# A change to a kernel

A Trainium2 kernel in raw Bass. Each change is traced through the code before it is run; then its result is given, and at the end why.

## The inputs

From the reference program:

~~~python
kernel_name = 'mk_audio_tower_d2_tok_audfeat512_r4_ba6bd4'
~~~

The reference program's inputs, by name, type and shape:

~~~text
x: float32 [16, 375, 128]
L0_tok_W: float32 [128, 640]
L0_tok_b: float32 [128]
L0_attn_Wq: float32 [512, 128]
L0_attn_Wk: float32 [512, 128]
L0_attn_Wv: float32 [512, 128]
L0_attn_Wo: float32 [128, 512]
L0_ffn_Ws: float32 [128, 8]
L0_ffn_bs: float32 [8]
L0_ffn_W1: float32 [8, 128, 512]
L0_ffn_b1: float32 [8, 512]
L0_ffn_W2: float32 [8, 512, 128]
L0_ffn_b2: float32 [8, 128]
L1_attn_W_qkv: float32 [128, 384]
L1_attn_b_qkv: float32 [384]
L1_attn_W_proj: float32 [128, 128]
L1_attn_b_proj: float32 [128]
L1_ffn_ln_g: float32 [128]
L1_ffn_ln_b: float32 [128]
L1_ffn_Wq: float32 [128, 128]
L1_ffn_Wk: float32 [128, 128]
L1_ffn_Wv: float32 [128, 128]
L1_ffn_Wo: float32 [128, 128]
L1_ffn_qn_g: float32 [64]
L1_ffn_kn_g: float32 [64]
L1_ffn_gate_W: float32 [128, 8]
L1_ffn_gate_b: float32 [8]
L1_ffn_W1: float32 [8, 128, 512]
L1_ffn_b1: float32 [8, 512]
L1_ffn_W2: float32 [8, 512, 128]
L1_ffn_b2: float32 [8, 128]
~~~

## The kernel

This version passes the check below. Parts that the changes do not touch are left out, as marked.

~~~python
from contextlib import ExitStack
import numpy as np
import concourse.bass as bass
from concourse import mybir
F32 = mybir.dt.float32
BF16 = mybir.dt.bfloat16
F16 = mybir.dt.float16
I32 = mybir.dt.int32
ALU = mybir.AluOpType
ACT = mybir.ActivationFunctionType
AX = mybir.AxisListType.X
P = 128
B, T_IN, C = 16, 375, 128
TAPS = 5
T = T_IN - TAPS + 1
NT = -(-T // P)
TP = NT * P
# ... lines 18 to 21 left out
E, FF = 8, 512
FC = FF // P
# ... lines 24 to 68 left out
    before = (row[:, None] < row[None, :]).astype(np.float32)
# ... lines 70 to 83 left out
COUNT_A = dict(scattered=16 * NT, spread_ready=2, rstd_ready=2, x_loaded=16, tdnn_psum=1, h0T_ready=1, h0_psum=1, h_ready=1, hn_ready=2, hnT_psum=2, hnT_hi=2, hnT_lo=2, qk_psum=H0,
# ... lines 85 to 96 left out
def attention0():
    where, pieces = {}, []
    for i in range(H0 + 1):
        if i < H0:
            for t in range(NT):
                where["s", i, t] = len(pieces)
                before = (len(pieces) - where["s", i - 1, t],) if i else (len(pieces) + 1,)
                pieces.append((before, (("PE", .33), ("ACT", .49))))
        if i:
            where["p", i - 1] = len(pieces)
            before = (len(pieces) - where["s", i - 1, NT - 1],) + ((len(pieces) - where["p", i - 2],) if i > 1 else ())
            pieces.append((before, (("PE", 1.86), ("ACT", 1.0))))
            where["q", i - 1] = len(pieces)
            pieces.append(((1,), (("SP", .05), ("X", 2.2))))
    return pieces
def attention1():
    where, pieces = {}, []
    for t in range(NQ + 1):
        if t < NQ:
            where["s", t] = len(pieces)
            before = (len(pieces) - where["s", t - 2],) if t >= 2 else (len(pieces) + 1,)
            pieces.append((before, (("PE", .9), ("ACT", .6))))
        if t:
# ... lines 120 to 122 left out
            pieces.append((before, (("PE", 1.3),) + whole))
# ... lines 124 to 158 left out
def plan(names, count, slots):
    pieces = [p for name in names for p in WORK[name]]
    program = {}
    for k, (_, chain) in enumerate(pieces):
        for i, (engine, us) in enumerate(chain):
            if engine != "X":
                program.setdefault(engine, []).append((k, i, us))
    free, idle = {e: 0.0 for e in program}, []
    order = {e: [] for e in program}
    at = {(r, e): 0 for r in range(count) for e in program}
    done, ended = {}, {}
    def ready(r, k, i):
# ... lines 171 to 173 left out
        if r >= slots:
            first.append(ended.get((r - slots, len(pieces) - 1)))
        return None if None in first else max(first, default=0.0)
    while True:
# ... lines 178 to 194 left out
        if e == "PE":
            idle.append(when - free[e])
        end = free[e] = when + us
        order[e].append(r)
# ... lines 199 to 211 left out
def in_order(engine, stages, runs, names, order, idle=None, fill=None):
# ... lines 213 to 230 left out
def tower(nc, w, out):
    with ExitStack() as ctx:
# ... lines 233 to 239 left out
        bank = ctx.enter_context(nc.psum_tensor("bank", [P, 8, 512], F32))
# ... lines 241 to 244 left out
        yT_hi_all, yT_lo_all = dram("yT_hi_all", [B, P, T], F16), dram("yT_lo_all", [B, P, T], F16)
        gateT_all = dram("gateT_all", [B, E, T])
        PLAIN = ["c_rows", "c_heads", "c_heads_hi", "c_sel0", "c_part", "c_ident", "c_rank", "lng", "lnb", "qkg", "m1_b1", "m1_b2",
                 "tokW", "tokb", "Wo", "Wq1", "Wk1", "Wv1", "Wp1", "Wqkv2", "Wo2", "c_live", "c_part16", "c_first", "c_deep", "c_upto", "c_spread", "c_count"]
        MASKS = {"c_band_q": ("bandq", BF16), "c_band_k": ("bandk", BF16), "c_later_q": ("laterq", BF16),
                 "c_later_k": ("laterk", BF16), "c_before": ("before", F16), "c_pick": ("pick", F16)}
        res = {n: sb(n, list(w[n].shape)) for n in PLAIN}
        mask = {n: sb(MASKS[n][0], list(w[n].shape), MASKS[n][1]) for n in MASKS}
        SPLIT = ["Wq", "Wk", "Wv", "m0_Wg", "m1_Wg"]
        hi = {n: sb(n + "_hi", list(w[n].shape), F16) for n in SPLIT}
        lo = {n: sb(n + "_lo", list(w[n].shape), F16) for n in SPLIT}
        BIAS = ["m0_bg", "m1_bg", "bqk1", "bv1", "bp1", "m0_b12"]
        bias = {n: sb(n, list(w[n].shape), F16) for n in BIAS}
        ident = res["c_ident"]
        identb = sb("identb", [P, P], BF16)
        ones = sb("ones", [P, TP], F16)
        ones_all = ones[:, 0:P]
        up_hi, up_lo = sb("up_hi", [P, E, FF], F16), sb("up_lo", [P, E, FF], F16)
        down = sb("down", [P, E, FC, C])
        expert_loaded, up_made = signal("expert_loaded"), signal("up_made")
        h_all = sb("h_all", [P, B, NT, C])
        bias_hi = {n: h_all[0:w[n].shape[0], B - 1 - i, :, :].rearrange("p t c -> p (t c)").bitcast(F16)[:, 0:w[n].shape[1]]
# ... lines 267 to 272 left out
        ARENA = 9072
        SIGNALS = max(len(COUNT_A), len(COUNT_C))
        for q in SLOTS:
# ... lines 276 to 282 left out
            slots.append(z)
# ... lines 284 to 295 left out
            z.hT_hi, z.hT_lo = (z.hT[:, TP // 2 * i:TP // 2 * i + TP // 2].bitcast(F16) for i in range(2))
# ... lines 297 to 300 left out
            z.KB = own("KB", [D0 + H0 + 1, H0, TP], F16)
# ... lines 302 to 306 left out
            z.one = own("one", [P, NT, E], F16)
            z.gT = own("gT", [E, TP])
            arena = own("arena", [P, ARENA])
            z.arena = arena
            class Carver:
                at = 0
            def carve(words, dt, pattern, parts=P, **sizes):
                v = arena[0:parts, Carver.at:Carver.at + words]
# ... lines 315 to 318 left out
            z.QS = carve(hw, F16, "p (a n) -> p a n", a=H0)
            z.QB = carve(hw, F16, "p (a n) -> p a n", a=H0)
            z.KS = carve(hw, F16, "p (a n) -> p a n", a=H0)
# ... lines 322 to 330 left out
            Carver.at = 0
            z.q1_hi = carve(TP * G1 // 2, F16, "p (g n) -> p g n", g=G1)
            z.q1_st = carve(TP * G1 // 2, F16, "p (g n) -> p g n", g=G1)
            z.q1_m = z.q1_st
            z.qz_hi = carve(TP * G1 * J1 // 2, F16, "p (g j n) -> p g j n", g=G1, j=J1)
            z.qz_st = carve(TP * G1 * J1 // 2, F16, "p (g j n) -> p g j n", g=G1, j=J1)
            z.qz_m = z.qz_hi
            ring_at = Carver.at
            z.P1 = carve(NQ * H1 * QT, F32, "p (t a n) -> p t a n", t=NQ, a=H1)
            z.k1_d = arena[:, ring_at:ring_at + G1 * TP].rearrange("p (g n) -> p g n", g=G1)
            z.Mexp = arena[:, ring_at + G1 * TP:ring_at + G1 * TP + NT * G1 * P]\
                .rearrange("p (t g n) -> p t g n", t=NT, g=G1)
            z.V1 = carve(NQ * H1 * (D1 + 1), F32, "p (t a d) -> p t a d", t=NQ, a=H1)
            z.k1_hi, z.k1_lo = (carve(G1 * (HALF + TP + HALF) // 2, F16, "p (g n) -> p g n", g=G1) for _ in range(2))
            z.O1 = [x.rearrange("p (t n) -> p t n", t=NT) for x in (z.hn[0:QT].rearrange("p t c -> p (t c)"), z.h0T[0:QT, :])]
            z.O1T = arena[:, 0:TP]
            z.y_hi, z.y_lo = (carve(TP // 2, F16, "p n -> p n") for _ in range(2))
            Carver.at = 3 * hw
            z.sq = carve(NT * 2 * C, F32, "p (t c) -> p t c", t=NT)
            z.qk = carve(NT * 2 * C, F32, "p (t a d) -> p t a d", t=NT, a=4)
        class Rows:
            IN, OUT = 4, 4
            at = 0
        def rows_carve(words, dt, pattern, **sizes):
            v = slots[0].arena[:, Rows.at:Rows.at + words]
            Rows.at += words
            assert Rows.at <= ARENA
            return (v if dt == F32 else v.bitcast(dt)).rearrange(pattern, **sizes)
        Rows.x = rows_carve(Rows.IN * C, F32, "p (b n) -> p b n", b=Rows.IN)
        Rows.y = rows_carve(Rows.OUT * C, F32, "p (b n) -> p b n", b=Rows.OUT)
        Rows.xT_hi, Rows.xT_lo = (rows_carve(P, F16, "p (b n) -> p b n", b=2) for _ in range(2))
        Rows.hid = rows_carve(2 * FF, F32, "p (b n) -> p b n", b=2)
        Rows.hidT = rows_carve(2 * FF, F32, "p (b c n) -> p b c n", b=2, c=FC)
        Rows.zeros = rows_carve(C, F32, "p n -> p n")
        class Table:
            at = 0
        def table(parts, shape, dt=F32):
            n = int(np.prod(shape))
            v = slots[1].arena[0:parts, Table.at:Table.at + n]
            Table.at += n
            v = v if dt == F32 else v.bitcast(dt)
            return v if len(shape) == 1 else v.rearrange("p (a b) -> p a b", a=shape[0])
        Table.count, Table.tiles, Table.skip = (table(P, [E]) for _ in range(3))
        Table.over = table(P, [E, DEEP])
        Table.beyond, Table.back = table(P, [B * NT, E]), table(P, [B * NT])
        Table.end, Table.sums = table(1, [E]), table(1, [E, E])
        Table.past, Table.skipped = table(1, [ROUTED, E]), table(1, [ROUTED, E])
# ... lines 378 to 384 stand in the diff
        assert numbers == list(experts_range)
        rows_loaded = [signal(f"rows_loaded{b}") for b in range(Rows.IN)]
        rows_stored = [signal(f"rows_stored{b}") for b in range(Rows.OUT)]
        class Dense:
            pass
        halves = []
        for q in SLOTS:
            d = Dense()
            halves.append(d)
            at = 0
            arena = slots[q].arena
            d.gateB = arena[:, at:at + E * T].rearrange("p (e n) -> p e n", e=E)
# ... lines 397 to 402 stand in the diff
            at += 2 * T
            d.gateT = arena[0:E, at:at + T]
            at += T
            assert at <= ARENA
        for d in halves:
            q = halves.index(d)
            d.y_loaded, d.gateB_loaded, d.gateT_loaded = (signal(f"{n}_loaded{q}") for n in ("yT", "gateB", "gateT"))
        def flat(x):
            k = len(x.shape)
            return x if k == 2 else x.rearrange({3: "p a b -> p (a b)", 4: "p a b c -> p (a b c)"}[k])
        AREA = ARENA // 2
        rounds, room = [[]], AREA
        for n in SPLIT + BIAS + list(MASKS):
            words = int(np.prod(w[n].shape[1:]))
            if words > room:
                rounds.append([])
                room = AREA
            r = len(rounds) - 1
            at = AREA * (r // 2 % 2) + AREA - room
            rounds[-1].append((n, slots[r % 2].arena[0:w[n].shape[0], at:at + words]))
            room -= words
        assert len(rounds) <= 2
        landed = [signal(f"round{r}_landed") for r in range(len(rounds))]
        FIRST = ["tokW", "tokb", "c_ident"]
        LATER = [n for n in PLAIN if n not in FIRST]
        first_loaded, zeros_ready, constants_ready = (signal(n) for n in ("first_loaded", "zeros_ready", "constants_ready"))
        def load_constants(sp):
            for r, what in enumerate(rounds):
                for n, land in what:
                    sp.dma_start(land, flat(w[n])).then_inc(landed[r], 16)
            for n in LATER[0::2]:
                sp.dma_start(res[n][:], w[n]).then_inc(load, 16)
        def load_and_cast_constants(act):
            for n in FIRST:
                act.dma_start(res[n][:], w[n]).then_inc(first_loaded, 16)
            for z in slots:
                act.dma_start(z.xf, w["x"][z.q]).then_inc(first_loaded, 16)
            for n in LATER[1::2]:
                act.dma_start(res[n][:], w[n]).then_inc(load, 16)
            for r, what in enumerate(rounds):
                act.wait_ge(landed[r], 16 * len(what))
                for n, land in what:
                    to = hi[n][:] if n in SPLIT else bias_hi[n] if n in BIAS else mask[n][:]
                    nc.scalar.activation(flat(to), land, ACT.Copy).then_inc(hi_made, 1)
            act.wait_ge(first_loaded, 16 * (len(FIRST) + 2))
        def make_constants(dve):
            v = nc.vector
            for z in slots:
                v.memset(z.h0T[:, T:], 0.0).then_inc(zeros_ready, 1)
            v.memset(ones[:], 1.0)
            v.memset(power[:], -0.5)
            for z in slots:
                v.memset(z.V[:, :, :, D0:2 * D0], 1.0)
                v.memset(z.Mx[:, H0 * NT:], -1.0)
            dve.wait_ge(load, 16 * len(LATER))
            made = 0
            for r, what in enumerate(rounds):
                for n, land in what:
                    made += 1
                    dve.wait_ge(hi_made, made)
                    if n in SPLIT:
                        v.tensor_tensor(flat(lo[n][:]), land, flat(hi[n][:]), ALU.subtract)
                    elif n in BIAS:
                        own_part = res["c_part16" if n == "m0_b12" else "c_part"]
                        v.scalar_tensor_tensor(bias[n][:], bias_hi[n], own_part[:, 0:1], land, ALU.mult, ALU.add)
            dve.wait_ge(first_loaded, 16 * (len(FIRST) + 2))
            v.tensor_copy(filled[:], res["c_first"][:])
            for z in slots:
                for at, n, rows in ((0, T, res["c_sel0"][:, 0:H0]), (T, TP - T, res["c_sel0"][:, H0:])):
                    v.tensor_copy(z.KB[D0:, :, at:at + n], rows.unsqueeze(2).to_broadcast([H0 + 1, H0, n]))
            v.tensor_copy(identb[:], ident[:]).then_inc(constants_ready, 1)
        def tile(t):
            return slice(P * t, P * (t + 1))
        def tiles(x):
            return x.rearrange("p (t c) -> p t c", t=NT)
        def per_tile(x):
            return x[:].unsqueeze(2).to_broadcast([P, NT, E])
        INNER = slice(HALF, HALF + TP)
        def half_of(odd):
            return slice(D0 * odd, D0 * odd + D0)
        def sum_rows(pair):
            return (slice(0, 4 * EARLY), pair) if pair < EARLY else (slice(32, 36), 0)
        ROOT = D0 ** -0.5
        M_ROW = 16
        def runs_of(count, banks):
            for z in slots:
                z.count, z.b = count, banks * z.q
                z.s = dict(zip([*count, "vector_step"][1:], z.signals))
                z.steps[0] = 0
            return [slots[seq % 2](seq // 2, seq) for seq in range(B)]
        def next_phase():
            nc.all_engine_barrier()
            for z in slots:
# ... lines 496 to 501 stand in the diff
            if step == 0:
                g.dma_start(flat(down[:]), flat(w[f"m{f}_W1"])).then_inc(expert_loaded, 16)
            elif e < E:
                made = 2 * (E * f + e)
                if e == 0:
                    pool.wait_ge(expert_loaded, 32 * f + 16)
                land = flat(down[:]).rearrange("p (e n) -> p e n", e=E)[:, e, :]
                g.tensor_copy(up_hi[:, e, :], land).then_inc(up_made, 1)
                pool.wait_ge(up_made, made + 1)
# ... lines 511 to 517 stand in the diff
            @block.sync
            def _(sp):
                load_constants(sp)
                def tdnn(z):
                    if z.seq + 2 < B:
                        sp.wait_ge(z.s["tdnn_psum"], z.at("tdnn_psum", 1))
                        sp.dma_start(z.xf, w["x"][z.seq + 2]).then_inc(z.s["x_loaded"], 16)
                    yield
                def qkv(z):
                    for i in range(H0):
                        if i % 2:
                            sp.wait_ge(z.s["qk_hi"], z.at("qk_hi", 2 * i + 2))
                            sp.dma_start(z.KS[D0:, i - 1:i + 1, :], z.KS[0:D0, i - 1:i + 1, :])\
                                .then_inc(z.s["k_copied"], 16)
                        else:
                            sp.wait_ge(z.s["qk_hi"], z.at("qk_hi", 2 * i + 2))
                            sp.dma_start(z.QB[0:D0, i:i + 2, :], z.QS[0:D0, i:i + 2, :]).then_inc(z.s["q_copied"], 16)
                        yield
                def heads(z):
                    s = z.s
                    for hd in range(H0):
                        pair, odd = divmod(hd, 2)
                        rows, i = sum_rows(pair)
                        at = rows.start + 4 * i + 2 * odd
                        row = D0 * (1 - odd)
                        sp.wait_ge(s["sums_ready"], z.at("sums_ready", hd + 1))
                        sp.dma_start(z.sums[at:at + 2, :], z.own_sums[row:row + 1, pair % 2, :].rearrange("o (c n) -> o c n", c=2))\
                            .then_inc(s[f"sums_loaded{hd % 4}"], 16)
                        yield
                stages = {"tdnn": tdnn, "qkv": qkv, "heads": heads}
                in_order("SP", stages, runs, ATTENTION0, order)
            @block.tensor
            def _(pe):
                mm, tr = nc.tensor.matmul, nc.tensor.transpose
                def mm3(to, a, b, start=True, stop=True):
                    mm(to, a[0], b[0], start=start, stop=False)
                    mm(to, a[0], b[1], start=False, stop=False)
                    return mm(to, a[1], b[0], start=False, stop=stop)
                made = []
                def keep_busy(z, b):
                    for _ in range(min(int(z.idle / .45), 8) if made else 0):
                        mm(bank[:, z.b + b, 0:NQ * QT], identb[:], flat(mask["c_band_k"][:]), start=True, stop=True)
                def weights(n, at):
                    return hi[n][at], lo[n][at]
                def tdnn(z):
                    s = z.s
                    if z.k:
                        pe.wait_ge(s["x_loaded"], z.at("x_loaded", 0))
# ... lines 566 to 568 left out
                    for k in range(TAPS):
                        i = mm(bank[:, z.b, 0:T], res["tokW"][:, k, :], z.xf[:, k:k + T], start=k == 0, stop=k == TAPS - 1)
# ... lines 571 to 577 left out
                def norm(k):
                    def stage(z):
                        if k == 0:
                            pe.wait_ge(z.s["h_ready"], z.at("h_ready", 1))
# ... lines 582 to 592 left out
                def qkv(z):
                    s = z.s
                    keep_busy(z, 3)
                    if not made:
                        pe.wait_ge(constants_ready, 1)
                        made.append(z)
# ... lines 599 to 657 left out
                def out0(z):
                    s = z.s
                    def spread(c):
                        rows, i = sum_rows(c)
                        for half in range(2):
                            n = mm(bank[:, z.b + c % 3, TC * half:TC * half + TC], res["c_spread"][rows, i, half, :],
                                   z.parts[rows, :], start=True, stop=True)
                        n.then_inc(s["spread_psum"], 1)
                    def project(c):
                        pe.wait_ge(s["o_norm"], z.at("o_norm", c + 1))
                        for t in range(NT):
                            at = slice(P * t, P * t + ROWS[t])
                            n = mm(bank[0:ROWS[t], z.b + 3, tile(t)], z.U[:, c, at], res["Wo"][:, c, :], start=c == 0 and t == 0,
# ... lines 671 to 687 left out
                def route(z):
# ... lines 689 to 700 left out
                    mm(place, mask["c_before"][:], flat(z.one[:]), start=True, stop=True)
# ... lines 702 to 712 left out
            def _(act):
                fn = nc.scalar.activation
                load_and_cast_constants(act)
                def tdnn(z):
                    act.wait_ge(z.s["tdnn_psum"], z.at("tdnn_psum", 1))
                    fn(z.h0T[:, 0:T], bank[:, z.b, 0:T], ACT.Relu, bias=res["tokb"][:, 0:1]).then_inc(z.s["h0T_ready"], 1)
                    yield
                    act.wait_ge(z.s["h0_psum"], z.at("h0_psum", 1))
                    fn(z.h[:], tiles(bank[:, z.b + 1, 0:TP]), ACT.Copy).then_inc(z.s["h_ready"], 1)
# ... lines 722 to 776 left out
            def _(dve):
# ... lines 778 to 785 left out
                def lower(to, x, high):
                    return v.tensor_tensor(to, x, high, ALU.subtract)
                def add_to_h(z, b):
                    for some, n in ((slice(0, NT - 1), P), (slice(NT - 1, NT), LAST)):
                        i = v.tensor_tensor(z.h[0:n, some, :], tiles(bank[0:n, z.b + b, 0:TP])[:, some, :], z.h[0:n, some, :], ALU.add)
                    link(z, i)
                def norm(k):
                    def stage(z):
                        if k == 0:
                            dve.wait_ge(z.s["h_ready"], z.at("h_ready", 1))
# ... lines 796 to 806 left out
                        for t in range(NT):
                            i = v.tensor_scalar(z.hn[:, t, :], z.h[:, t, :], z.mv[:, t, 0:1], z.rstd[:, t:t + 1],
                                                ALU.subtract, ALU.mult)
# ... lines 810 to 858 left out
                def route(z):
# ... lines 860 to 863 left out
                    v.tensor_tensor(z.lm[:], lg, per_tile(z.gm), ALU.subtract).then_inc(s["logits_shift"], 1)
                    dve.wait_ge(s["logits_shift"], z.at("logits_shift", 1))
                    link(z, v.scalar_tensor_tensor(z.ga[:], z.lm[:], 0.0, res["c_rank"][:], ALU.is_equal, ALU.mult))
                    link(z, v.tensor_reduce(z.gb[:], z.ga[:], AX, ALU.max))
                    link(z, v.tensor_tensor(z.ga[:], z.ga[:], per_tile(z.gb), ALU.is_equal))
                    v.tensor_tensor(z.one[:], z.ga[:], per_tile(res["c_live"]), ALU.mult).then_inc(s["chosen"], 1)
# ... lines 870 to 884 left out
            def _(pool):
# ... lines 886 to 889 left out
                def norm(k):
                    def stage(z):
                        root(z, k, NT)
                        if k == 0:
                            expert_weights(pool, 0, z.seq)
# ... lines 895 to 905 left out
                pool.wait_ge(expert_loaded, 32)
        next_phase()
        with nc.Block() as block:
            s = experts
            @block.vector
            def _(dve):
# ... lines 912 to 922 left out
                v.memset(Rows.zeros, 0.0).then_inc(s["zeros_set"], 1)
                t = Table
                link(v.tensor_copy(t.tail, filled[0:1, :]))
                link(v.tensor_tensor(t.count, filled[:], res["c_first"][:], ALU.subtract))
                link(v.tensor_tensor(t.over, t.count.unsqueeze(2).to_broadcast([P, E, DEEP]),
                                     res["c_deep"][:].unsqueeze(1).to_broadcast([P, E, DEEP]), ALU.is_gt))
                link(v.tensor_reduce(t.tiles, t.over, AX, ALU.add))
                link(v.tensor_tensor(t.sums, res["c_upto"][:], t.tiles[0:1, :].unsqueeze(1).to_broadcast([1, E, E]), ALU.mult))
                link(v.tensor_reduce(t.end, t.sums, AX, ALU.add))
                link(v.tensor_tensor(t.past, res["c_count"][:].unsqueeze(2).to_broadcast([1, ROUTED, E]),
# ... lines 933 to 939 left out
                link(v.scalar_tensor_tensor(t.where, res["c_count"][:], float(P), t.where, ALU.mult, ALU.add))
                v.tensor_copy(t.row, t.where).then_inc(s["tables_ready"], 1)
                place = place_all[:].rearrange("p b t -> p (b t)")
                link(v.scalar_tensor_tensor(t.beyond, place.unsqueeze(2).to_broadcast([P, B * NT, E]), float(-CAP),
                                            res["c_first"][:].unsqueeze(1).to_broadcast([P, B * NT, E]), ALU.add, ALU.is_ge))
                link(v.tensor_tensor(t.beyond, t.beyond, t.skip.unsqueeze(1).to_broadcast([P, B * NT, E]), ALU.mult))
                link(v.tensor_reduce(t.back, t.beyond, AX, ALU.add))
                link(v.tensor_tensor(place_i[:].rearrange("p b t -> p (b t)"), place, t.back, ALU.subtract))
                for j in range(-2, ROUTED + 1):
                    i = j + 2
                    if 0 <= i < ROUTED:
                        dve.wait_ge(s["rowsT_hi"], i + 1)
                        v.tensor_tensor(Rows.xT_lo[:, i % 2, :], bank[:, i % 2, 0:P], Rows.xT_hi[:, i % 2, :], ALU.subtract)\
                            .then_inc(s["rowsT_lo"], 1)
                    i = j
                    if 0 <= i < ROUTED:
                        dve.wait_ge(s["hidT_psum"], i + 1)
                        v.tensor_copy(flat(Rows.hidT[:, i % 2, :, :]), bank[:, 4 + i % 2, :]).then_inc(s["hidT_ready"], 1)
                    i = j - 1
                    if 0 <= i < ROUTED:
                        dve.wait_ge(s["down_psum"], i + 1)
                        if i >= Rows.OUT:
                            dve.wait_ge(rows_stored[i % Rows.OUT], 16 * (i // Rows.OUT))
                        v.tensor_copy(Rows.y[:, i % Rows.OUT, :], bank[:, 6 + i % 2, 0:C]).then_inc(s["down_ready"], 1)
            @block.sync
            def _(sp):
                sp.wait_ge(s["zeros_set"], 1)
# ... lines 967 to 975 left out
                for j in range(-Rows.IN, ROUTED + 1):
# ... lines 977 to 983 left out
                    if 0 <= i < ROUTED:
                        sp.wait_ge(s["down_ready"], i + 1)
# ... lines 986 to 990 left out
            def _(pe):
# ... lines 992 to 998 left out
                for j in range(-2, ROUTED + 1):
# ... lines 1000 to 1004 left out
                    if 0 <= i < ROUTED:
# ... lines 1006 to 1012 left out
                        mm(to, of_expert(mask["c_pick"], e), bias["m0_b12"][:, 0:FF], start=False, stop=True)\
                            .then_inc(s["hid_psum"], 1)
                    i = j
                    if 0 <= i < ROUTED:
                        pe.wait_ge(s["gelu_done"], i + 1)
                        for c in range(FC):
                            n = tr(bank[:, 4 + i % 2, tile(c)], Rows.hid[:, i % 2, tile(c)], ident[:])
                        n.then_inc(s["hidT_psum"], 1)
                    i = j - 1
                    if 0 <= i < ROUTED:
                        pe.wait_ge(s["hidT_ready"], i + 1)
                        if i >= 2:
                            pe.wait_ge(s["down_ready"], i - 1)
                        e, to = chosen.pop(i), bank[:, 6 + i % 2, 0:C]
                        mm(to, of_expert(mask["c_pick"], e), bias["m0_b12"][:, FF:FF + C], start=True, stop=False)
                        for c in range(FC):
                            n = mm(to, Rows.hidT[:, i % 2, c, :], of_expert(down[:, :, c, :], e), start=False,
                                   stop=c == FC - 1)
                        n.then_inc(s["down_psum"], 1)
            @block.scalar
            def _(act):
# ... lines 1034 to 1038 left out
                for j in range(-2, ROUTED):
# ... lines 1040 to 1044 left out
                    if 0 <= i < ROUTED:
                        act.wait_ge(s["hid_psum"], i + 1)
                        fn(Rows.hid[:, i % 2, :], bank[:, 2 + i % 2, :], ACT.Gelu).then_inc(s["gelu_done"], 1)
# ... lines 1048 to 1050 left out
        with nc.Block() as block:
# ... lines 1052 to 1076 left out
            def _(pe):
# ... lines 1078 to 1082 left out
                def keep_busy(z):
                    for _ in range(min(int(z.idle / .45), 8)):
                        mm(bank[:, 6, 0:NQ * QT], identb[:], flat(mask["c_band_k"][:]), start=True, stop=True)
# ... lines 1086 to 1098 left out
                def bproj(z):
                    s = z.s
                    x = await_hnT(z, 0)
                    for i in range(4):
# ... lines 1103 to 1107 left out
                        mm(bank[:, z.b + i % 3, 0:TP], res["Wq1" if i < G1 else "Wk1"][:, g, :], x, start=False, stop=True)\
                            .then_inc(s["qk_psum"], 1)
                        yield
                    for i in range(2):
                        pe.wait_ge(s["qk_hi"], z.at("qk_hi", i + 2))
                        pe.wait_ge(s["qk_lo"], z.at("qk_lo", i + 2))
                        for u in range(3):
# ... lines 1115 to 1117 left out
                            n = mm(to, z.hT[:, QT * t:QT * t + P], res["Wv1"][:], start=False, stop=True)
# ... lines 1119 to 1148 left out
                def bheads(z):
                    s = z.s
                    pe.wait_ge(s["bq2_ready"], z.at("bq2_ready", 1))
                    for t in range(NQ + 1):
                        if t < NQ:
# ... lines 1154 to 1157 left out
                            keys, queries = slice(QT * t, QT * t + P), slice(QT * t, QT * t + QT)
                            for g in range(G1):
                                at = slice(QT * J1 * g, QT * J1 * (g + 1))
# ... lines 1161 to 1176 left out
                def bout(z):
# ... lines 1178 to 1184 left out
                    for t in range(NT):
                        mm(bank[:, z.b + 1, tile(t)], ones[:, 0:P], bias["bp1"][:], start=True, stop=False)
                        i = mm(bank[:, z.b + 1, tile(t)], z.O1T[:, tile(t)], res["Wp1"][:], start=False, stop=True)
                    i.then_inc(s["attn_psum"], 1)
                    yield
                def cproj(z):
                    s = z.s
                    x = await_hnT(z, 1)
                    for t in range(NT):
                        mm(bank[:, z.b + t, 0:3 * C], x[:, tile(t)], res["Wqkv2"][:], start=True, stop=True)\
# ... lines 1195 to 1248 left out
                def cout(z):
# ... lines 1250 to 1256 left out
                    mm(bank[:, z.b + 1, 0:TP], res["Wo2"][:], z.OT, start=True, stop=True).then_inc(s["y_psum"], 1)
# ... lines 1258 to 1277 left out
            def _(act):
# ... lines 1279 to 1285 left out
                def bproj(z):
# ... lines 1287 to 1292 left out
                    for j in range(J1):
                        fn(z.qz_hi[:, :, j, :], z.q1_hi[:], ACT.Copy, scale=res["c_heads_hi"][:, j:j + 1])\
# ... lines 1295 to 1360 left out
            def _(dve):
# ... lines 1362 to 1366 left out
                def lower(to, x, high):
                    return v.tensor_tensor(to, x, high, ALU.subtract)
# ... lines 1369 to 1376 left out
                def norm(k):
                    def stage(z):
# ... lines 1379 to 1385 left out
                        if k == 1:
                            for t in range(NT):
                                i = v.scalar_tensor_tensor(z.hn[:, t, :], z.h[:, t, :], z.mv[:, t, 0:1], res["lng"][:],
                                                           ALU.subtract, ALU.mult)
# ... lines 1390 to 1392 left out
                        for t in range(NT):
                            if k == 0:
                                i = v.tensor_scalar(z.hn[:, t, :], z.h[:, t, :], z.mv[:, t, 0:1], z.rstd[:, t:t + 1],
                                                    ALU.subtract, ALU.mult)
                            else:
                                i = v.scalar_tensor_tensor(z.hn[:, t, :], z.hn[:, t, :], z.rstd[:, t:t + 1],
                                                           res["lnb"][:], ALU.mult, ALU.add)
# ... lines 1400 to 1402 left out
                def bproj(z):
                    s = z.s
                    rows = res["c_rows"]
# ... lines 1406 to 1416 left out
                    for j in range(J1):
                        i = v.tensor_scalar(z.qz_st[:, :, j, :], z.q1_st[:], res["c_heads"][:, j:j + 1], None, ALU.mult)
                    i.then_inc(s["bqz_ready"], 1)
                    yield
                def bmax(z):
# ... lines 1422 to 1434 left out
                    link(z, v.scalar_tensor_tensor(z.q1_m[:], z.q1_hi[:], res["c_rows"][:, 1:2],
                                                   bank[:, z.b:z.b + G1, 0:TP], ALU.mult, ALU.subtract))
                    for j in range(J1):
                        i = v.tensor_scalar(z.qz_m[:, :, j, :], z.q1_m[:], res["c_heads"][:, j:j + 1], None, ALU.mult)
# ... lines 1439 to 1453 left out
                def cproj(z):
                    s = z.s
                    for t in range(NT):
                        dve.wait_ge(s["v_ready"], z.at("v_ready", MID["v_ready"] + t + 1))
                        i = v.tensor_tensor(z.qk[:, t, :, :], bank[:, z.b + t, 0:2 * C].rearrange("p (a d) -> p a d", a=4),
                                            res["qkg"][:], ALU.mult)
# ... lines 1460 to 1489 left out
                        yield
                def cout(z):
                    dve.wait_ge(z.s["y_hi"], z.at("y_hi", 1))
                    lower(z.y_lo, bank[:, z.b + 1, 0:TP], z.y_hi).then_inc(z.s["y_lo"], 1)
                    yield
                def combine(z):
                    dve.wait_ge(z.gathered, z.at("gathered", 16 * NT))
                    for t in range(NT):
                        n = ROWS[t]
                        i = v.scalar_tensor_tensor(z.h[0:n, t, :], z.rows_in[0:n, t, :], top_all[0:n, z.seq, t:t + 1],
                                                   z.h[0:n, t, :], ALU.mult, ALU.add)
                    i.then_inc(z.s["combined"], 1)
                    dve.wait_ge(z.s["combined"], z.at("combined", 1))
                    yield
                def cgate(z):
                    s = z.s
                    dve.wait_ge(s["logits_psum"], z.at("logits_psum", 1))
                    lg = bank[:, z.b + 2, 0:NT * E].rearrange("p (t e) -> p t e", t=NT)
                    link(z, v.tensor_reduce(z.gm[:], lg, AX, ALU.max))
                    v.tensor_tensor(z.lm[:], lg, per_tile(z.gm), ALU.subtract).then_inc(s["logits_shift"], 1)
                    yield
                    dve.wait_ge(s["gate_exp"], z.at("gate_exp", 1))
                    link(z, v.tensor_reduce(z.gs[:], z.ge[:], AX, ALU.add))
                    link(z, v.reciprocal(z.gr[:], z.gs[:]))
                    v.tensor_tensor(z.gate[:], z.ge[:], per_tile(z.gr), ALU.mult).then_inc(s["gate_ready"], 1)
                    yield
                stages = {"combine": combine, "norm2": norm(0), "norm3": norm(1), "bproj": bproj, "bmax": bmax, "bheads": bheads, "bout": bout, "cproj": cproj, "cmax": cmax, "cheads": cheads, "cout": cout, "cgate": cgate}
                in_order("DVE", stages, runs, LAYER1, order)
            @block.gpsimd
            def _(pool):
                g = nc.gpsimd
                def combine(z):
                    if z.k:
                        pool.wait_ge(z.s["combined"], z.at("combined", 0))
                    for t in range(NT):
                        g.indirect_dma_start(
                            out=z.rows_in[0:ROWS[t], t, :], out_offset=None, in_=sorted_y,
                            in_offset=bass.IndirectOffsetOnAxis(ap=place_i[0:ROWS[t], z.seq, t:t + 1], axis=0))\
                            .then_inc(z.gathered, 16)
                    yield
                def bproj(z):
                    pool.wait_ge(z.s["hn_ready"], z.at("hn_ready", 1))
                    for x in (z.k1_hi, z.k1_lo):
                        g.memset(x[:, :, 0:HALF], 0.0)
                        g.memset(x[:, :, HALF + TP:], 0.0)
                    g.memset(z.V1[:, :, :, D1:], 1.0)
                    g.memset(z.Mexp[:], 0.0).then_inc(z.s["margins_set"], 1)
                    yield
# ... lines 1538 to 1548 stand in the diff
                    root(z, 2, 4 * NT)
# ... lines 1550 to 1556 stand in the diff
            N = B * E
            def hid_bank(n, c):
                return bank[:, c, 0:T]
            @block.sync
            def _(sp):
                def fetch(seq):
                    d = halves[seq % 2]
                    if seq >= 2:
                        sp.wait_ge(s["hid_psum"], FC * E * (seq - 1))
                    sp.dma_start(d.yT_hi, yT_hi_all[seq]).then_inc(d.y_loaded, 16)
                    sp.dma_start(d.yT_lo, yT_lo_all[seq]).then_inc(d.y_loaded, 16)
                    if seq >= 2:
                        sp.wait_ge(s["gated"], E * (seq - 1))
                    sp.dma_start(flat(d.gateB), gateT_all[seq].rearrange("e n -> (e n)").partition_broadcast(P))\
                        .then_inc(d.gateB_loaded, 16)
                    if seq >= 2:
                        sp.wait_ge(s["out_psum"], seq - 1)
                    sp.dma_start(d.gateT, gateT_all[seq]).then_inc(d.gateT_loaded, 16)
                def store(seq):
                    sp.wait_ge(s["h_ready"], seq + 1)
                    for t in range(NT):
                        sp.dma_start(out[seq, P * t:P * t + ROWS[t], :], h_all[0:ROWS[t], seq, t, :]).then_inc(s["h_stored"], 16)
                fetch(0)
                fetch(1)
                for seq in range(B):
                    store(seq)
                    if seq + 2 < B:
                        fetch(seq + 2)
                sp.wait_ge(s["h_stored"], 16 * NT * B)
            @block.tensor
            def _(pe):
                mm = nc.tensor.matmul
                def up(n):
                    seq, e = divmod(n, E)
                    d = halves[seq % 2]
                    if e == 0:
                        pe.wait_ge(d.y_loaded, 32 * (seq // 2 + 1))
                    for c in range(FC):
                        if n:
                            pe.wait_ge(s["gelu_done"], FC * (n - 1) + c + 1)
                        to = hid_bank(n, c)
                        mm(to, up_hi[:, e, tile(c)], d.yT_hi, start=True, stop=False)
                        mm(to, up_hi[:, e, tile(c)], d.yT_lo, start=False, stop=False)
                        mm(to, up_lo[:, e, tile(c)], d.yT_hi, start=False, stop=True).then_inc(s["hid_psum"], 1)
                def down_to(n):
                    e = n % E
# ... lines 1603 to 1611 stand in the diff
                    pe.wait_ge(d.gateT_loaded, 16 * (seq // 2 + 1))
                    pe.wait_ge(s["summed"], E * (seq + 1))
                    if seq >= 2:
                        pe.wait_ge(s["h_ready"], seq - 1)
                    for t in range(NT):
                        to = bank[0:ROWS[t], 6 + seq % 2, tile(t)]
                        at = slice(P * t, P * t + ROWS[t])
                        mm(to, d.gateT[:, at], res["m1_b2"][:], start=True, stop=False)
                        i = mm(to, d.acc[:, at], ident[:], start=False, stop=True)
                    i.then_inc(s["out_psum"], 1)
                LAG = 3
                for n in range(N + LAG):
                    if n < N:
                        up(n)
                    if 1 <= n <= N:
                        down_to(n - 1)
                    if n >= E + LAG - 1 and (n - LAG + 1) % E == 0:
                        rows_out((n - LAG + 1) // E - 1)
            @block.scalar
            def _(act):
                for n in range(N):
                    seq, e = divmod(n, E)
# ... lines 1634 to 1641 stand in the diff
            def _(dve):
                v = nc.vector
                def add_rows(seq):
                    dve.wait_ge(s["out_psum"], seq + 1)
                    for t in range(NT):
                        n = ROWS[t]
                        i = v.tensor_tensor(h_all[0:n, seq, t, :], bank[0:n, 6 + seq % 2, tile(t)], h_all[0:n, seq, t, :],
# ... lines 1649 to 1656 stand in the diff
                        dve.wait_ge(s["down_psum"], n + 1)
                        if n >= 2:
                            dve.wait_ge(s["summed"], n - 1)
                        v.tensor_tensor(halves[n % 2].gated, bank[:, 4 + n % 2, 0:T], halves[seq % 2].gateB[:, e, :], ALU.mult)\
                            .then_inc(s["gated"], 1)
                    if n >= E + LAG - 1 and (n - LAG + 1) % E == 0:
                        add_rows((n - LAG + 1) // E - 1)
            @block.gpsimd
            def _(pool):
                g = nc.gpsimd
                for n in range(N):
                    seq, e = divmod(n, E)
                    d = halves[seq % 2]
                    pool.wait_ge(s["gated"], n + 1)
                    if e == 0:
                        if seq >= 2:
                            pool.wait_ge(s["out_psum"], seq - 1)
                        g.tensor_copy(d.acc, halves[n % 2].gated).then_inc(s["summed"], 1)
                    else:
                        pool.wait_ge(s["summed"], n)
                        g.tensor_tensor(d.acc, d.acc, halves[n % 2].gated, ALU.add).then_inc(s["summed"], 1)
        nc.all_engine_barrier()
def layout(i):
    f = {k: np.asarray(v) for k, v in i.items()}
    a = np.ascontiguousarray
    def rows_of(b, n):
        r = np.zeros((P,) + b.shape[1:], np.float32)
        r[:n * len(b)] = np.tile(b, (n, 1))
        return r
    def twice(b):
        return rows_of(b.reshape(1, -1), 2)
    def chunks(m, n):
        return a(m.reshape(n, P, m.shape[-1]).transpose(1, 0, 2))
    w = {"x": a(f["x"].transpose(0, 2, 1)),
         "tokW": chunks(f["L0_tok_W"].T, TAPS), "tokb": a(f["L0_tok_b"].reshape(P, 1)),
         "Wq": a(f["L0_attn_Wq"].T), "Wk": a(f["L0_attn_Wk"].T), "Wv": a(f["L0_attn_Wv"].T),
         "Wo": chunks(f["L0_attn_Wo"].T, 4)}
    for pre, src, wg, bg in (("m0_", "L0_ffn_", "Ws", "bs"), ("m1_", "L1_ffn_", "gate_W", "gate_b")):
        w[pre + "Wg"] = a(f[src + wg])
        w[pre + "bg"] = twice(f[src + bg])
        w[pre + "W1"] = a(f[src + "W1"].transpose(1, 0, 2))
        w[pre + "b1"] = a(f[src + "b1"].reshape(E, FC, P).transpose(2, 0, 1))
        w[pre + "W2"] = a(f[src + "W2"].reshape(E, FC, P, C).transpose(2, 0, 1, 3))
        w[pre + "b2"] = a(f[src + "b2"])
    w["m0_b12"] = rows_of(np.concatenate([f["L0_ffn_b1"], f["L0_ffn_b2"]], 1), 2)
    del w["m0_b1"], w["m0_b2"]
    wqkv, bqkv = f["L1_attn_W_qkv"], f["L1_attn_b_qkv"]
    bias = np.zeros((2, G1 * P), np.float32)
# ... lines 1705 to 1732 left out
~~~

## The check

Each version is built for the chip and then run in the instruction-level simulator with its race detector on. The run must end, and the outputs must be finite and agree with the reference within bounds. A version can fail by a data race, a semaphore race, a deadlock, NaN or inf, wrong values, a read of memory that it has not written, or a refusal by the build. The simulator fills memory that was never written with NaN and refuses most reads of bytes that still belong to an earlier tile. The race detector takes semaphore waits and drains, with what follows from them, as order. Queue order serves between TensorE's matmuls and transposes, except in the row-tile case below; on another engine it does not order a compute instruction's write after an earlier compute instruction's read, whatever the distance. It also counts as data races, when nothing orders them, two engines on one PSUM bank and 32-partition quadrant, reads included; two matmuls from different row tiles of one tiling mode into one bank and quadrant; and two Pool instructions in which different Q7 cores both read or both write the same 16 partitions, the cores being counted from each operand's start partition. A wait on an engine's compute instruction covers its earlier compute instructions. Most reads of SBUF or PSUM bytes last written under another tensor's name are refused, padding included.

## Change 1, to the kernel above

~~~diff
--- before.py
+++ after.py
@@ -378,7 +378,7 @@
         Table.which, Table.where = table(1, [ROUTED]), table(1, [ROUTED])
         Table.expert, Table.row, Table.tail = table(1, [ROUTED], I32), table(1, [ROUTED], I32), table(1, [E], I32)
         experts = {n: signal("experts_" + n) for n in """tables_ready tails_zeroed rowsT_psum rowsT_hi rowsT_lo
-            hid_psum gelu_done hidT_psum hidT_ready down_psum down_ready zeros_set gated summed out_psum h_ready
+            hid_psum gelu_done hid_hi hid_lo hidT_psum hidT_ready down_psum down_ready zeros_set gated summed out_psum h_ready
             h_stored""".split()}
         numbers = [x.num for x in experts.values()]
         experts_range = range(numbers[0], numbers[-1] + 1)
@@ -397,6 +397,9 @@
             at += E * T
             d.hid = arena[:, at:at + FC * T].rearrange("p (c n) -> p c n", c=FC)
             at += FC * T
+            d.hid_hi, d.hid_lo = (arena[:, a:a + FC * TP // 2].bitcast(F16).rearrange("p (c n) -> p c n", c=FC)[:, :, 0:T]
+                                  for a in (at, at + FC * TP // 2))
+            at += FC * TP
             d.yT_hi, d.yT_lo = (arena[:, a:a + TP // 2].bitcast(F16)[:, 0:T] for a in (at, at + TP // 2))
             at += TP
             d.gated, d.acc = arena[:, at:at + T], arena[:, at + T:at + 2 * T]
@@ -496,6 +499,8 @@
                 nc.gpsimd.sem_clear(z.sem_range)
             nc.gpsimd.sem_clear(experts_range)
             nc.all_engine_barrier()
+        down_hi, down_lo = (down[:, E // 2 * i:E // 2 * i + E // 2, :, :].rearrange("p e c n -> p (e c n)").bitcast(F16)
+                            .rearrange("p (e c n) -> p e c n", e=E, c=FC) for i in range(2))
         def expert_weights(pool, f, step):
             g = nc.gpsimd
             e = step - 1
@@ -511,7 +516,21 @@
                 g.tensor_tensor(up_lo[:, e, :], land, up_hi[:, e, :], ALU.subtract).then_inc(up_made, 1)
             elif e == E:
                 pool.wait_ge(up_made, 2 * E * (f + 1))
-                g.dma_start(flat(down[:]), flat(w[f"m{f}_W2"])).then_inc(expert_loaded, 16)
+                if f == 0:
+                    g.dma_start(flat(down[:]), flat(w["m0_W2"])).then_inc(expert_loaded, 16)
+                else:
+                    g.dma_start(flat(res["Wo"][:]), flat(w["m1_W2"][:, 0])).then_inc(expert_loaded, 16)
+            elif f == 1 and e <= 2 * E:
+                e -= E + 1
+                land = flat(res["Wo"][:])
+                made = 4 * E + 2 * e
+                pool.wait_ge(expert_loaded, 64 + 16 * e)
+                g.tensor_copy(flat(down_hi[:, e]), land).then_inc(up_made, 1)
+                pool.wait_ge(up_made, made + 1)
+                g.tensor_tensor(flat(down_lo[:, e]), land, flat(down_hi[:, e]), ALU.subtract).then_inc(up_made, 1)
+                if e + 1 < E:
+                    pool.wait_ge(up_made, made + 2)
+                    g.dma_start(land, flat(w["m1_W2"][:, e + 1])).then_inc(expert_loaded, 16)
         runs = runs_of(COUNT_A, 4)
         order, idle = plan(ATTENTION0, B, len(slots))
         with nc.Block() as block:
@@ -1538,11 +1557,12 @@
                 def root(z, k, n):
                     pool.wait_ge(z.s["spread_ready"], z.at("spread_ready", k + 1))
                     g.tensor_tensor(z.rstd[:, 0:n], z.ve[:, 0:n], power[:, 0:n], ALU.pow).then_inc(z.s["rstd_ready"], 1)
+                rooted = []
                 def norm(k):
                     def stage(z):
                         root(z, k, NT)
-                        if k == 0:
-                            expert_weights(pool, 1, z.seq)
+                        expert_weights(pool, 1, len(rooted))
+                        rooted.append((z.seq, k))
                         yield
                     return stage
                 def cproj(z):
@@ -1550,7 +1570,7 @@
                     yield
                 stages = {"combine": combine, "norm2": norm(0), "norm3": norm(1), "bproj": bproj, "cproj": cproj}
                 in_order("POOL", stages, runs, LAYER1, order)
-                pool.wait_ge(expert_loaded, 64)
+                pool.wait_ge(up_made, 6 * E)
         next_phase()
         with nc.Block() as block:
             s = experts
@@ -1603,9 +1623,13 @@
                     d = halves[n % 2]
                     if n >= 2:
                         pe.wait_ge(s["gated"], n - 1)
+                    to = bank[:, 4 + n % 2, 0:T]
                     for c in range(FC):
-                        pe.wait_ge(s["gelu_done"], FC * n + c + 1)
-                        i = mm(bank[:, 4 + n % 2, 0:T], down[:, e, c, :], d.hid[:, c, :], start=c == 0, stop=c == FC - 1)
+                        pe.wait_ge(s["hid_hi"], 2 * n + c // 2 + 1)
+                        mm(to, down_hi[:, e, c, :], d.hid_hi[:, c, :], start=c == 0, stop=False)
+                        mm(to, down_lo[:, e, c, :], d.hid_hi[:, c, :], start=False, stop=False)
+                        pe.wait_ge(s["hid_lo"], 2 * n + c // 2 + 1)
+                        i = mm(to, down_hi[:, e, c, :], d.hid_lo[:, c, :], start=False, stop=c == FC - 1)
                     i.then_inc(s["down_psum"], 1)
                 def rows_out(seq):
                     d = halves[seq % 2]
@@ -1634,8 +1658,8 @@
                     d = halves[n % 2]
                     for c in range(FC):
                         act.wait_ge(s["hid_psum"], FC * n + c + 1)
-                        if n >= 2 and c == 0:
-                            act.wait_ge(s["down_psum"], n - 1)
+                        if n >= 2:
+                            act.wait_ge(s["hid_lo"], 2 * (n - 2) + c // 2 + 1)
                         nc.scalar.activation(d.hid[:, c, :], hid_bank(n, c), ACT.Gelu_apprx_tanh,
                                              bias=res["m1_b1"][:, e, c:c + 1]).then_inc(s["gelu_done"], 1)
             @block.vector
@@ -1649,8 +1673,19 @@
                                             ALU.add)
                     i.then_inc(s["h_ready"], 1)
                 LAG = 3
-                for n in range(N + LAG):
-                    if n < N:
+                for n in range(-1, N + LAG):
+                    if n + 1 < N:
+                        d = halves[(n + 1) % 2]
+                        for c in range(0, FC, 2):
+                            some = slice(c, c + 2)
+                            dve.wait_ge(s["gelu_done"], FC * (n + 1) + c + 2)
+                            if n >= 1 and c == 0:
+                                dve.wait_ge(s["down_psum"], n)
+                            v.tensor_copy(d.hid_hi[:, some, :], d.hid[:, some, :]).then_inc(s["hid_hi"], 1)
+                            dve.wait_ge(s["hid_hi"], 2 * (n + 1) + c // 2 + 1)
+                            v.tensor_tensor(d.hid_lo[:, some, :], d.hid[:, some, :], d.hid_hi[:, some, :], ALU.subtract)\
+                                .then_inc(s["hid_lo"], 1)
+                    if 0 <= n < N:
                         seq, e = divmod(n, E)
                         if e == 0:
                             dve.wait_ge(halves[seq % 2].gateB_loaded, 16 * (seq // 2 + 1))
~~~

### Trace

1. The hunks, in order.
 - Two semaphores, `hid_hi` and `hid_lo`, join the `experts` block.
 - Each `Dense` arena gains `d.hid_hi` and `d.hid_lo`, FC*TP words in all, and later views shift.
 - `down_hi` and `down_lo` become fp16 views over the two halves of `down`.
 - `expert_weights` for f=1 now streams m1_W2 per expert through `res["Wo"]` and splits it on Pool, with `expert_loaded` and `up_made`.
 - Pool's `norm` in layer 1 steps by `len(rooted)`, and the tail wait becomes `up_made >= 6 * E`.
 - `down_to` issues three fp16 matmuls per chunk into bank 4+n%2.
 - The ACT guard on `d.hid` moves from `down_psum` to `hid_lo`.
 - The DVE loop starts at -1 and splits `d.hid` one expert ahead.

2. Semaphores. Is the assertion `numbers == list(experts_range)` disturbed? The names come from one comprehension, so the two new numbers fall inside the range, and `next_phase` clears it. Dense is the only printed user of the new pair. The total number of semaphores cannot be formed because the COUNT tables are partly left out; growth is two.

3. Arena. T=371, TP=384, FC=4, E=8. gateB 2968, hid 1484 gives 4452, new 1536 gives 5988, yT 384 gives 6372, gated and acc 742 gives 7114, gateT 371 gives 7485. The assertion is against 9072, so it fits. `arena[:, a:a+768]` bitcast to F16 is 1536 elements, split 4 by 384 and cut to 371. Readers use exactly 0:T, and the DVE writes exactly 0:T, so no unwritten pad is read.

4. Views of `down`. `[:, 4i:4i+4]` is 4*4*128 = 2048 words, which is 4096 fp16 = 8*4*128. Each half holds all eight experts. `flat(down_hi[:, e])` is three-dimensional and flattens to 512 columns. `res["Wo"]` is built by `chunks(..., 4)` and used as a [128,128] rhs per c, so it is also 512 words; `w["m1_W2"][:, 0]` is [P, 4, 128]. Shapes match.

5. Is writing the views safe while `down` still holds m1_W1? Step 0 of f=1 issues W1 into `down` (`expert_loaded` 48). Steps 1 to 8 convert, `up_made` going from 16 to 32. Step 9 (e==8) does `pool.wait_ge(up_made, 2 * E * (f + 1))`, that is 32, before the Wo DMA. The first `tensor_copy` into `down_hi` comes at step 10, after that wait on the same queue, so every read of W1 has completed.

6. Stream counts. Step 9: DMA raises `expert_loaded` to 64. Step 10: e=9 becomes 0, wait 64, copy raises `up_made` to 33, wait 33, subtract gives 34, wait 34, DMA raises to 80. Step 13: e becomes 3, wait 112, made=38, ends at 40, DMA to 128. Step 17: e=16 passes `e <= 2 * E`, becomes 7, wait 64+112=176, made=46, ends at 48, no further DMA. Only one of these DMAs is in flight at a time, so partial increments of two cannot mix, the hazard the Trainium skill's DMA page describes. The overwrite of `land` follows `up_made >= made + 2`, which covers both reads.

7. Are there enough steps? `rooted` grows once per call of either norm stage, 16 sequences times two, giving steps 0 to 31. Steps 18 onward fall through all branches. The append follows the call with no yield between, so interleaving cannot repeat a step. For f=0, z.seq is 0..15; step 9 loads m0_W2 as before, and steps 10 to 15 fail `f == 1`. The end wait is 6*8=48, which matches.

8. Does anyone still read Wo in layer 1? The printed use is `project` in the first phase; `bout` uses Wp1 and `cout` uses Wo2. Barriers separate the phases. Some layer-1 lines are left out; the printed ones show no reader. In the experts phase `down` is still read as fp32, before layer 1 begins.

9. The DVE split, m=n+1. n=-1: m=0, waits `gelu_done` 2 then 4, raises `hid_hi` 1, `hid_lo` 1, then 2, 2. n=0: m=1, buffer 1, no reuse. n=1: m=2 rewrites buffer 0 after `down_psum >= 1`, meaning `down_to(0)` finished. In the middle, n=50: m=51, `gelu_done` 206 and 208, `down_psum` 50 covers `down_to(49)`, the prior reader of buffer 1. Last, n=126: m=127, `gelu_done` 510 and 512. n=127 converts nothing and gates; n=128..130 only reach `add_rows`. The guard `0 <= n < N` keeps n=-1 out.
 The subtraction waits `hid_hi >= 2m + c//2 + 1`, its own copy's count, so the DVE read-after-write the Trainium skill's Vector page warns of is covered.

10. Does the DVE's write of `hid_hi` race its own earlier read two experts back? That read raised `hid_lo`, PE waited on it before its third matmul, and `down_psum` returned to DVE. The order is closed through PE.

11. ACT rewriting `d.hid`: for n>=2 it waits `hid_lo >= 2(n-2) + c//2 + 1`. n=2, c=1 needs 1, the subtract of chunks 0,1 of expert 0; c=2 needs 2. The copy that read the same chunks precedes that subtract and is covered. PE no longer reads `d.hid`, so losing the `down_psum` wait exposes nothing.

12. PE: `down_to(n)` waits `hid_hi` and `hid_lo` at 2n+1 for c=0,1 and 2n+2 for c=2,3, matching step 9. Bank 4+n%2 is reused after `gated >= n-1`. `start` only on the first of twelve matmuls clears the bits; the others accumulate. All are 371 columns, within a bank, and both operands are fp16 from partition 0.

13. Deadlock, with DVE now one ahead? DVE iteration n needs gelu(n+1), so up(n+1), which PE issues before `down_to(n)`. up(n+1) needs gelu(n), which needs `hid_lo` of n-2, done. convert(n+1) needs `down_to(n-1)`, issued before up(n+1), whose inputs came in iteration n-2. Gating n then needs `down_to(n)`, whose inputs came in iteration n-1. At n=10, `add_rows(0)` needs `rows_out(0)`, which needs `summed` 8, from `gated` 8. At n=15, convert(16) needs up(16), which needs the yT loads of fetch(2), behind `h_ready` 1 and `hid_psum` 32; the rest of fetch(2) waits for `gated` 8 and `out_psum` 1; all met by iteration 10. No cycle appears.

14. Values: hi·hi, lo·hi and hi·lo are kept; the dropped product is near 2^-22 relative, so agreement should hold. The order of factors is consistent with `down` as lhsT.

15. Weighing: no fault was found. The riskiest access is Pool's write of `down_hi` over m1_W1, closed by `pool.wait_ge(up_made, 2 * E * (f + 1))`; second is the reuse of `d.hid_hi`, closed by `dve.wait_ge(s["down_psum"], n)`. What remains is the unseen semaphore total and unseen readers of Wo. The forecast is a pass.

Verdict before the run: it passes the check (chance of passing: 88 in 100).

### Result

The version passed the check. It also gave the right result on a Trainium2 chip.

## Why change 1 passed

A near version failed with a data race:

~~~text
RaceCondition: Single-core race (core 0)
READ(s_down) without proper synchronization with prior op WRITE(s_down) that updates expert_loaded to 48, but this READ only waited on expert_loaded >= 32. The prior op is SDMA packets on SWDGE queue 0 (qPoolDynamic) engines 0,1,2,3,4,5,6,7,8,9,10,11,12,13,14,15 (#56 on engine 0).
Prior Instruction I-23664 :  PL DMACopy out=[dt.float32@s_down_set:[[4096, 128], [1, 4096]]] in=[dt.float32@in_m1_W1_set:[[4096, 128], [1, 4096]]] queue=qPoolDynamic mode=Copy oob_is_err=True cce_op=AluOpType.bypass single_packet=False ant_dge_precooked=False  update:S[expert_loaded]+=16
[cut]
~~~

From that version to this one:

~~~diff
--- before.py
+++ after.py
@@ -1558,8 +1558,10 @@
                     pool.wait_ge(z.s["spread_ready"], z.at("spread_ready", k + 1))
                     g.tensor_tensor(z.rstd[:, 0:n], z.ve[:, 0:n], power[:, 0:n], ALU.pow).then_inc(z.s["rstd_ready"], 1)
+                rooted = []
                 def norm(k):
                     def stage(z):
                         root(z, k, NT)
-                        expert_weights(pool, 1, 2 * z.seq + k)
+                        expert_weights(pool, 1, len(rooted))
+                        rooted.append((z.seq, k))
                         yield
                     return stage
~~~

The weak point is the order in which Pool takes the steps of `expert_weights`. Only step 1 (`e == 0`) waits for the m1_W1 load: `pool.wait_ge(expert_loaded, 32 * f + 16)`, 48 for f=1. Steps 2 to 8 read `down` with no load wait of their own; they rely on step 1 standing earlier on the Pool queue. The weight stream needs steps 0 to 17, more than 16 sequences give, so both norm stages now call it. `len(rooted)`, followed by `rooted.append((z.seq, k))`, numbers the calls in emission order, however `plan` interleaves the two norms.

The near version passed `2 * z.seq + k`. With two sequences in flight, norm2 of sequence 1 (step 2) can be emitted before norm3 of sequence 0 (step 1). The message fits: a READ of `s_down` against I-23664, the m1_W1 load that brings `expert_loaded` to 48, with only 32 waited for, the value in the first phase's closing `pool.wait_ge(expert_loaded, 32)`. The reading instruction is cut; likely it is step 2's `tensor_copy` into `up_hi`. The layer-1 order is not printed.

The deciding rule, from the message, is that a read of DMA-written bytes must be ordered after that DMA, here by a wait reaching that DMA's count; the DMA page agrees that only the full increment means landed. Before the change, one call per sequence at `k == 0` gave that order.

The trace in hindsight. The forecast was right. Step 7 decided it: the count grows once per call with no yield between, so Pool meets steps 0 to 31 in order; steps 5 and 6 rest on that. It named only repetition as the danger, though the near version failed by misordering. Steps 2 and 8 left doubts on unprinted lines, the semaphore total and other readers of `Wo`; the pass settles both for this build and check. It also bears out step 14's expected agreement, though it does not measure the 2^-22.

To carry over. When a stage sequence that waits for its load only in one step is called from several interleaved stages, check that the step number follows the order of emission on the queue, not an index computed from sequence and stage.
